# A change to a kernel

A Trainium2 kernel in raw Bass. Each change is traced through the code before it is run; then its result is given, and at the end why.

## The inputs

From the reference program:

~~~python
kernel_name = 'mk_xattn_ffn_d1_seqx_r4_51f25f'
~~~

The reference program's inputs, by name, type and shape:

~~~text
x: float32 [4, 512, 512]
itok_BxS_13_99985: int32 [4, 512]
ctx_2048: float32 [4, 512, 512]
L0_ffn_router_w: float32 [8, 512]
L0_ffn_wg: float32 [8, 512, 512]
L0_ffn_wu: float32 [8, 512, 512]
L0_ffn_wd: float32 [8, 512, 512]
~~~

## The kernel

This version passes the check below. Parts that the changes do not touch are left out, as marked.

~~~python
from contextlib import ExitStack
import concourse.bass as bass
from concourse import mybir
ALU = mybir.AluOpType
ACT = mybir.ActivationFunctionType
X = mybir.AxisListType.X
F32 = mybir.dt.float32
F32R = mybir.dt.float32r
BF16 = mybir.dt.bfloat16
F16 = mybir.dt.float16
I8 = mybir.dt.int8
I16 = mybir.dt.int16
I32 = mybir.dt.int32
U32 = mybir.dt.uint32
P = 128
N = 2048
D = 512
K = D // P
TILES = N // P
E1, E2 = 4, 8
B1 = TILES + E1 - 1
B2 = TILES + E2 - 1
MATS = 3 * E2
ID_STEP = 25000 // E1
EPS = 1e-5
QMAX = 127.0
CAP = N + P
FILLER_BLOCK = E2 * CAP
SCRATCH_ROWS = FILLER_BLOCK + P
ROW = D + 8
RSTD, INV, SCALE, NEG, TOKEN, CUBE, RATIO = range(D, D + 7)
BEYOND = 1.0e9
MASKED = 1 << 20
EARLY, EARLY_AFTER = 5, 14
FULL = 9
RUNS = 2 * E2 + 1
DVE_COLS = 512
FOLD = 5
LEFT, RIGHT = E2, E2 + D
WIDTH = D + 2 * E2
CR_TICK = FOLD - 1
SOLO = range(FOLD + 4, 16)
RING, ROWS = 5, 3
WARM_UP = (9, 3)
TICKS, STEPS = B1 + 1, B2 + 5
GROUPS = [range(0, 3), range(3, EARLY), range(EARLY, FULL), range(9, 11), range(11, 15), range(15, 19), range(19, B2)]
EXTRA = (21, 22)
ORDER = [m for m in range(MATS) if m not in EXTRA]
ABOVE = 2
assert len(ORDER) == TICKS + ABOVE
X_MATRIX = 19
X_USERS = range(RING - 1, B1, RING)
SUM_PIECES = 4
EXTRA_CUTS = (0, 704, 1376, 2048)
SCALE_PIECES = len(EXTRA_CUTS) - 1
FIRST_PIECE = (3, 11)
EXTRA_SUMS = {FIRST_PIECE[i] + j: (i, j) for i in range(2) for j in range(SUM_PIECES)}
EXTRA_TOTAL = {FIRST_PIECE[i] + SUM_PIECES: i for i in range(2)}
EXTRA_MEAN = {FIRST_PIECE[i] + SUM_PIECES + 1: i for i in range(2)}
EXTRA_SCALES = {FIRST_PIECE[i] + SUM_PIECES + 1 + j: (i, j) for i in range(2) for j in range(SCALE_PIECES)}
EXTRA_CUT = {FIRST_PIECE[i] + SUM_PIECES + 1 + SCALE_PIECES: i for i in range(2)}
def moe_program(nc, x_in, tokens_in, ctx_in, ctx_rows_in, router_in, weights_in, out):
    with ExitStack() as whole:
        stack = [whole]
        def sb(name, shape, dt):
            return stack[-1].enter_context(nc.sbuf_tensor(name, shape, dt))
        def sem(name):
            return whole.enter_context(nc.semaphore(name))
        x1_rows = nc.dram_tensor("x1_rows", [SCRATCH_ROWS, ROW], F32).ap()
        banks = whole.enter_context(nc.psum_tensor("banks", [P, 8 * D], F32))
        bank = [banks[:, i * D:(i + 1) * D] for i in range(8)]
        ternary = sb("ternary", [P, MATS * K * D], BF16)
        staged = [sb(f"staged{i}", [P, K * D], F32) for i in range(2)]
        x = [sb(f"x{i}", [P, D], F32) for i in range(RING - 1)]
        x = [tile[:, :] for tile in x]
        hT_hi = sb("hT_hi", [P, D], F32R)
        p = sb("p", [P, D], F32)
        pT_hi, pT_lo = sb("pT_hi", [P, D], F32R), sb("pT_lo", [P, D], F32R)
        row = [sb(f"row{i}", [P, ROW], F32) for i in range(ROWS)]
        squares = sb("squares", [P, D], F32)
        filler = sb("filler", [P, ROW], F32)
        ident = sb("ident", [P, P], F32)
        ident16 = sb("ident16", [P, P], BF16)
        before = sb("before", [P, P], F32)
        before16 = sb("before16", [P, P], BF16)
        from16 = sb("from16", [P, P], BF16)
        ones = sb("ones", [P, P], F32)
        ones16 = sb("ones16", [P, P], BF16)
        iota_i = sb("iota_i", [P, P], I32)
        part_of_block = iota_i[:, :].bitcast(F32)
        iota = sb("iota", [P, P], F32)
        iota16 = sb("iota16", [P, P], F16)
        half_powers = sb("half_powers", [P, 2], F32)
        minus_one = sb("minus_one", [P, B2], F32)
        token1 = sb("token1", [P, TILES], F32)
        token1_i = sb("token1_i", [P, TILES], I32)
        token_ids = sb("token_ids", [P, TILES], I32)
        at_least = sb("at_least", [P, (E1 + 1) * TILES], F32)
        member = sb("member", [P, E1 * TILES], F32)
        scan = sb("scan", [P, E1 * TILES], F32)
        earlier = sb("earlier", [P, E1 * TILES], F32)
        placed = sb("placed", [P, E1 * TILES], F32)
        place = sb("place", [P, TILES], F32)
        place_block = sb("place_block", [P, TILES], I32)
        place_row = sb("place_row", [P, TILES], F32)
        small = sb("small", [P, 7, E1], F32)
        started1 = sb("started1", [P, B1 * (E1 - 1)], F32)
        valid = sb("valid", [P, B1], U32)
        pad1 = sb("pad1", [P, B1], F32)
        gather1 = sb("gather1", [P, B1], I32)
        expert1_f = sb("expert1_f", [P, B1], F32)
        expert1 = sb("expert1", [P, B1], I32)
        router = sb("router", [P, K * E2], F32)
        router_sum = sb("router_sum", [P, E2], F32)
        abs_sum = sb("abs_sum", [P, 2 * len(ORDER)], F32)
        dump = sb("dump", [P, K * D // SUM_PIECES], BF16)
        extra_sum = sb("extra_sum", [P, 2 * SUM_PIECES], F32)
        fence = sb("fence", [P, 8], F32)
        w_mean = sb("w_mean", [P, MATS], F32)
        w_scale = sb("w_scale", [P, MATS], F32)
        stats = sb("stats", [P, 6], F32)
        moments = [sb(f"moments{i}", [P, 2], F32) for i in range(2)]
        var_eps = [sb(f"var_eps{i}", [P, 1], F32) for i in range(2)]
        rstd1 = [sb(f"rstd1_{i}", [P, 1], F32) for i in range(2)]
        ln2 = [sb(f"ln2_{i}", [P, 5], F32) for i in range(2)]
        best = sb("best", [P, 8], F32)
        own_logits = [sb(f"own_logits{i}", [P, E2], F32) for i in range(2)]
        summed = sb("summed", [P, E2], F32)
        best_at = sb("best_at", [P, 8], U32)
        onehot = [sb(f"onehot{i}", [P, E2], BF16) for i in range(2)]
        picked_rank = sb("picked_rank", [P, E2], F32)
        index_f = [sb(f"index_f{i}", [P, 1], F32) for i in range(2)]
        store_at = [sb(f"store_at{i}", [P, 1], I32) for i in range(ROWS)]
        ebase16 = sb("ebase16", [P, E2], BF16)
        early_full = sb("early_full", [P, E2], I32)
        expert_block = sb("expert_block", [P, E2], F32)
        early_first = sb("early_first", [P, E2 + 1], F32)
        early_capped = sb("early_capped", [P, E2 + 1], F32)
        early_left = sb("early_left", [P, E2], F32)
        taken_full_ends = sb("taken_full_ends", [P, 3 * E2], I32)
        late_first = sb("late_first", [P, RUNS], F32)
        early_reached, late_reached = sb("early_reached", [P, E2 + 2], F32), sb("late_reached", [P, RUNS + 2], F32)
        early_delta, late_delta = sb("early_delta", [P, E2 + 2], F32), sb("late_delta", [P, RUNS + 2], F32)
        expert_step = sb("expert_step", [P, RUNS], F32)
        in_run = [sb(f"in_run{i}", [P, RUNS], F32) for i in range(2)]
        picked = [sb(f"picked{i}", [P, RUNS + 2], F32) for i in range(2)]
        slot_block = [sb(f"slot_block{i}", [P, 2], F32) for i in range(2)]
        base = [sb(f"base{i}", [P, 1], I32) for i in range(2)]
        expert2 = [sb(f"expert2_{i}", [P, 1], I32) for i in range(2)]
        run_last = sb("run_last", [P, RUNS], F32)
        begins = sb("begins", [P, 1], F32)
        gu_mean, gud_mean = sb("gu_mean", [P, RUNS], F32), sb("gud_mean", [P, RUNS], F32)
        slot_means = [sb("slot_means0", [P, 2], F32), sb("slot_means1", [P, 3], F32)]
        spread = scan[:, 0:3 * (B2 - EARLY)]
        by_slot = [member[:, 0:2 * EARLY], sb("by_slot1", [P, 3 * (B2 - EARLY)], F32)]
        masked, late_token = earlier[:, 0:B2 - EARLY].bitcast(I32), sb("late_token", [P, B2 - EARLY], I32)
        step, cube = placed[:, 0:B2 - EARLY], placed[:, 32:32 + B2 - EARLY]
        cap_scale, down_size = sb("cap_scale", [P, B2], F32), sb("down_size", [P, B2], F32)
        least_max = sb("least_max", [P, B2], F32)
        out_scale = sb("out_scale", [P, B2], F32)
# ... lines 161 to 175 left out
        def spare(matrix, n, dt):
            first = matrix * K * D
            return ternary[:, first:first + n].bitcast(dt)
# ... lines 179 to 181 left out
        ctx_raw = [spare(16 + 2 * e, 2 * K * D, F32) for e in range(E1)]
        assert ORDER[-1] % 3 == 2
# ... lines 184 to 189 left out
        def beside(halves, first):
            return halves[:, :].rearrange("p (e k w) -> p e k w", e=E1, k=K)[:, :, :, first:first + E2]
        staged_early = [spare(8, 2 * K * D, F32), spare(10, 2 * K * D, F32)]
        x.append(spare(X_MATRIX, 2 * D, F32))
        assert ORDER[X_MATRIX] == X_MATRIX and (B1 - 1) % RING < RING - 1 and X_USERS[-1] + 2 < X_MATRIX - ABOVE
# ... lines 195 to 197 left out
        extra = ctx_raw[E1 - 1]
        def cols_of(slots, col, n=1):
            if slots[0] < EARLY:
                tile, first = staged[slots[0] // 3], slots[0] % 3
            else:
                tile, first = late_rows, slots[0] - EARLY
            if len(slots) == 1:
                return tile[:, first * ROW + col:first * ROW + col + n]
            three = tile[:, first * ROW:(first + len(slots)) * ROW].rearrange("p (s c) -> p s c", c=ROW)
# ... lines 207 to 225 left out
        def side(halves, k):
            return halves.rearrange("p (c t two) -> p c two t", two=2, t=P)[:, k // 2, k % 2, :]
# ... lines 228 to 246 left out
        extra_in, extra_abs_ready, extra_total_ready, extra_mean_ready, extra_scale_ready, extra_part = (
            sem(n) for n in ("extra_in", "extra_abs_ready", "extra_total_ready", "extra_mean_ready", "extra_scale_ready",
# ... lines 249 to 267 left out
        slots_ready, experts2_ready, blocks_ready = (sem(n) for n in ("slots_ready", "experts2_ready", "blocks_ready"))
# ... lines 269 to 276 left out
        d_ready, out_ready, out_done = sem("d_ready"), sem("out_ready"), sem("out_done")
# ... lines 278 to 282 left out
        def shared(i):
            return sum(j not in SOLO for j in range(i + 1))
        def sizes_of(group):
            early = group_of(EARLY) - 1
            return 3 * min(group, early) + 6 * max(group - early, 0)
        def norm2_at(b):
            return 7 * min(b, EARLY_AFTER + 1) + 5 * max(b - EARLY_AFTER - 1, 0)
        block = whole.enter_context(nc.Block())
        @block.sync
        def _(sp):
            sp.dma_start(token_ids[:, :], tokens_in).then_inc(token_in, 16)
            sp.dma_start(router[:, :], router_in).then_inc(router_landed, 16)
            def load_context(e):
                sp.dma_start(ctx_raw[e], ctx_in[e]).then_inc(ctx_in_sem[e], 16)
            def load_weights(i):
                if i in (2, 3):
                    sp.dma_start(staged_of(i), weights_in[ORDER[i]]).then_inc(staged_early_in[i - 2], 16)
                    return
                if i >= 4:
                    last = i - 4 if i < 6 else i - 2
                    sp.wait_ge(dve_part, shared(last))
                    sp.wait_ge(act_part, last + 1)
                sp.dma_start(staged_of(i), weights_in[ORDER[i]]).then_inc(staged_in[i % 2], 16)
            load_context(0)
            load_weights(0)
            load_context(1)
            load_weights(1)
            sp.wait_ge(gathering, 2)
            load_context(2)
            load_weights(2)
            load_weights(3)
            load_context(3)
            def load_rows(e):
                sp.wait_ge(ctx_lo_ready, (0, 0, 1, E1 - 1)[e]) if e > 1 else None
                sp.dma_start(ctx_rows[e], ctx_rows_in[e]).then_inc(ctx_rows_in_sem[e], 16)
            for i in range(4, len(ORDER)):
                load_weights(i)
                if i == 5:
                    load_rows(0)
                    load_rows(1)
                    load_rows(2)
                if i == 5:
                    sp.wait_ge(made, 12)
                    sp.dma_start(x1_rows[FILLER_BLOCK:SCRATCH_ROWS], filler[:, :]).then_inc(filler_out, 16)
                if i == 8:
                    heads = x1_rows[0:FILLER_BLOCK].rearrange("(e c) w -> c e w", c=CAP)
                    sp.dma_start(heads[0:P], filler[:, None, :].to_broadcast([P, E2, ROW])).then_inc(filler_out, 16)
                if i == FIRST_PIECE[0] + ABOVE + 1:
                    sp.wait_ge(ctx_lo_ready, E1)
                    sp.dma_start(extra, weights_in[EXTRA[0]]).then_inc(extra_in, 16)
                    load_rows(3)
                if i == FIRST_PIECE[1] + ABOVE + 1:
                    sp.wait_ge(extra_part, SCALE_PIECES)
                    sp.dma_start(extra, weights_in[EXTRA[1]]).then_inc(extra_in, 16)
            def load(s):
                first = sp.value_load(base[s >= EARLY][s:s + 1, 0:1], min_val=0, max_val=SCRATCH_ROWS - P)
                sp.dma_start(cols_of([s], 0, ROW), x1_rows[bass.ds(first, P)]).then_inc(x1_in[s], 16)
            sp.wait_ge(slots_ready, 1)
            for b in range(EARLY_AFTER - ROWS + 1, EARLY_AFTER + 1):
                sp.wait_ge(row_out[b % ROWS], landed(b))
            for s in range(EARLY):
                if s % 3 == 0:
                    sp.wait_ge(dve_part, shared(len(ORDER) - 2 + s // 3))
                    sp.wait_ge(act_part, len(ORDER) - 1 + s // 3)
                load(s)
            sp.wait_ge(slots_ready, 2)
            for b in range(B1 - ROWS, B1):
                sp.wait_ge(row_out[b % ROWS], landed(b))
            sp.wait_ge(y_ready, B1)
            sp.wait_ge(filler_out, 32)
            for s in range(EARLY, B2):
                load(s)
        @block.gpsimd
        def _(pool):
            last_token, last_place = pool.alloc_register("last_token"), pool.alloc_register("last_place")
            pool.reg_mov(last_token, N - 1)
            pool.reg_mov(last_place, SCRATCH_ROWS - 1)
            pool.iota(iota_i[:, :], [[1, P]], base=0, channel_multiplier=0).then_inc(made, 1)
            pool.iota(token1_i[:, :], [[P, TILES]], base=1, channel_multiplier=1).then_inc(made, 1)
            pool.memset(ones_wide, 1.0).then_inc(made, 1)
            pool.memset(before[:, :], 0.0).then_inc(made, 1)
            pool.memset(ones[:, :], 1.0).then_inc(made, 1)
            pool.wait_ge(made, 4)
            pool.affine_select(before[:, :], before[:, :], [[-1, P]], ALU.is_ge, 1.0, base=0,
                               channel_multiplier=1).then_inc(made, 1)
            pool.memset(ident[:, :], 0.0).then_inc(made, 1)
            pool.wait_ge(made, 7)
            pool.affine_select(ident[:, :], ident[:, :], [[-1, P]], ALU.not_equal, 1.0, base=0,
                               channel_multiplier=1).then_inc(made, 1)
            pool.wait_ge(iota_read, 1)
            pool.memset(part_of_block, 1.0 / P).then_inc(part_made, 1)
            pool.memset(half_powers[:, :], -0.5).then_inc(made, 1)
            pool.memset(minus_one[:, :], -1.0).then_inc(made, 1)
            pool.memset(expert_step[:, :], 1.0).then_inc(made, 1)
            pool.memset(filler[:, :], 1.0).then_inc(made, 1)
            pool.wait_ge(made, 11)
            pool.memset(expert_step[:, 0:1], 0.0).then_inc(made, 1)
            pool.memset(expert_step[:, E2:E2 + 1], 1.0 - E2).then_inc(made, 1)
            pool.memset(expert_step[:, 2 * E2:], 0.0).then_inc(made, 1)
            pool.memset(early_first[:, 0:1], 0.0).then_inc(made, 1)
            pool.memset(late_first[:, 0:1], float(EARLY)).then_inc(made, 1)
            for runs, reached, delta in ((E2, early_reached, early_delta), (RUNS, late_reached, late_delta)):
                pool.memset(reached[:, runs:runs + 1], 0.0).then_inc(made, 1)
                pool.memset(delta[:, runs:runs + 1], 0.0).then_inc(made, 1)
                pool.memset(delta[:, runs + 1:], 1.0).then_inc(made, 1)
            pool.memset(early_delta[:, 0:1], 0.0).then_inc(made, 1)
            pool.memset(gu_mean[:, 2 * E2:], 1.0).then_inc(made, 1)
            pool.memset(run_last[:, 2 * E2:], float(FILLER_BLOCK)).then_inc(made, 1)
            pool.memset(gud_mean[:, 2 * E2:], 1.0).then_inc(made, 1)
            for r in row:
                pool.memset(r[:, RATIO + 1:], 0.0).then_inc(made, 1)
            def gather(b):
                if not 0 <= b < B1:
                    return
                if b == RING - 1:
# ... lines 398 to 400 left out
                pool.indirect_dma_start(x[b % RING], None, x_in,
                                        bass.IndirectOffsetOnAxis(ap=gather1[:, b:b + 1], axis=0),
                                        bounds_check=last_token, oob_is_err=False).then_inc(x_in_sem[b % RING], 16)
            def high_halves(e):
                pool.wait_ge(ctx_lo_ready, e)
                pool.wait_ge(ctx_in_sem[e], 16)
                pool.tensor_copy(whole_chunks(ctx_hi, e), ctx_raw[e].rearrange("p (k d) -> p k d", k=K))\
# ... lines 408 to 476 left out
            def store(b):
# ... lines 478 to 481 left out
                pool.indirect_dma_start(x1_rows, bass.IndirectOffsetOnAxis(ap=store_at[b % ROWS][:, :], axis=0),
# ... lines 483 to 513 left out
            def factors_of(group):
# ... lines 515 to 517 left out
                first, n = (EARLY, B2 - EARLY) if late else (0, EARLY)
                gu, gud = (by_slot[late][:, i * n + slots[0] - first:i * n + slots[-1] + 1 - first, None] for i in (0, 1))
# ... lines 520 to 522 left out
                done = sizes_of(group - 1)
                cubes = cols_of(slots, CUBE)
                if late:
# ... lines 526 to 528 left out
                    pool.wait_ge(sizes, done + 1)
                    pool.tensor_tensor(cube[:, which], step[:, which], step[:, which], ALU.mult).then_inc(sizes, 1)
                    pool.wait_ge(sizes, done + 2)
                    pool.tensor_tensor(cube[:, which], cube[:, which], step[:, which], ALU.mult).then_inc(sizes, 1)
                    done += 3
                    pool.wait_ge(sizes, done)
# ... lines 535 to 537 left out
                pool.wait_ge(sizes, done + 1)
# ... lines 539 to 554 left out
            def scatter(b):
# ... lines 556 to 561 left out
                pool.indirect_dma_start(out, bass.IndirectOffsetOnAxis(ap=token, axis=0),
# ... lines 563 to 576 left out
            for u in range(STEPS):
                if 0 <= u - 1 < B2 - 1:
                    output_scale(u - 1)
                if 0 <= u - 4 < B2:
                    scatter(u - 4)
                if u == B2:
                    output_scale(B2 - 1)
                for group in range(1, len(GROUPS)):
                    if u == GROUPS[group][0] - 1:
                        factors_of(group)
            pool.wait_ge(out_done, 16 * B2)
        @block.scalar
        def _(act):
            act.preload_act_table(ACT.Silu)
            def high_halves(e):
                act.wait_ge(ctx_in_sem[e], 16)
                nc.scalar.activation(whole_chunks(ctx_hi, e), ctx_raw[e].rearrange("p (k d) -> p k d", k=K), ACT.Copy)\
                    .then_inc(ctx_hi_ready, 1)
            def sum_abs(i):
                if i >= len(ORDER):
                    return
                m = ORDER[i]
                if m == X_MATRIX:
                    act.wait_ge(x1_ready, X_USERS[-1] + 1)
                if m == 12:
                    act.wait_ge(crT_ready, E1 // 2)
                if m == 18:
                    act.wait_ge(logits_ready, FOLD)
                if m > EXTRA[1]:
                    act.wait_ge(extra_part, SCALE_PIECES * len(EXTRA))
                if i in (2, 3):
                    act.wait_ge(staged_early_in[i - 2], 16)
                else:
                    act.wait_ge(staged_in[i % 2], 16 * (i // 2 + (i < 2)))
                nc.scalar.activation(ternary[:, m * K * D:(m + 1) * K * D], staged_of(i), ACT.Abs,
                                     accum_out=abs_sum[:, 2 * i:2 * i + 1]).then_inc(abs_ready, 1)
            def scale_part(i):
                m, first = ORDER[i], 0 if i in SOLO else DVE_COLS
                act.wait_ge(w_scale_ready, i + 1)
                nc.scalar.activation(ternary[:, m * K * D + first:(m + 1) * K * D].bitcast(I16),
                                     staged_of(i)[:, first:], ACT.Copy, scale=w_scale[:, m:m + 1])\
                    .then_inc(act_part, 1)
            def sum_piece(x, j):
                n = K * D // SUM_PIECES
                act.wait_ge(extra_in, 16 * (x + 1))
                if x or j:
                    act.wait_ge(extra_abs_ready, SUM_PIECES * x + j)
                nc.scalar.activation(dump[:, :], extra[:, j * n:(j + 1) * n], ACT.Abs,
                                     accum_out=extra_sum[:, SUM_PIECES * x + j:SUM_PIECES * x + j + 1])\
                    .then_inc(extra_abs_ready, 1)
            def scale_piece(x, j):
                m, first, end = EXTRA[x], EXTRA_CUTS[j], EXTRA_CUTS[j + 1]
                act.wait_ge(extra_scale_ready, x + 1)
                if x == 0 and j == 0:
                    act.wait_ge(crT_ready, E1 // 2)
                if j == 0:
                    act.wait_ge(extra_abs_ready, SUM_PIECES * (x + 1))
                else:
                    act.wait_ge(extra_part, SCALE_PIECES * x + j)
                nc.scalar.activation(ternary[:, m * K * D + first:m * K * D + end].bitcast(I16),
                                     extra[:, first:end], ACT.Copy, scale=w_scale[:, m:m + 1])\
                    .then_inc(extra_part, 1)
            def evict_pT(b):
                if not 0 <= b < B1:
                    return
                act.wait_ge(pT_ready, b + 1)
                nc.scalar.activation(pT_hi[:, :], pT_ps[:, :], ACT.Copy).then_inc(pT_hi_ready, 1)
            def square(b):
                if not 0 <= b < B1:
                    return
                act.wait_ge(mean2_ready, b + 1)
                if b >= 1:
                    act.wait_ge(largest_ready, b)
                nc.scalar.activation(squares[:, :], row[b % ROWS][:, 0:D], ACT.Square,
                                     bias=row[b % ROWS][:, NEG:NEG + 1],
                                     accum_out=ln2[b % 2][:, 1:2]).then_inc(squares_ready, 1)
            def silu(b):
                if not 0 <= b < B1:
                    return
                act.wait_ge(a_ready, b + 1)
                act.wait_ge(rstd1_ready, b + 1)
                if b >= 1:
                    act.wait_ge(pT_ready, b)
                nc.scalar.activation(p[:, :], a_ps(b), ACT.Silu, scale=rstd1[b % 2][:, :]).then_inc(sil_ready, 1)
            def evict_x1T(b):
                if not 0 <= b < FOLD:
                    return
                act.wait_ge(x1T_ready, b + 1)
                if b >= 1:
                    act.wait_ge(logits_ready, b)
                else:
                    act.wait_ge(ctx_lo_ready, 2)
                nc.scalar.activation(x1T, x1T_ps[:, :], ACT.Copy).then_inc(x1T_copied, 1)
            def copy_cr(pair):
                act.wait_ge(cr_ready, pair + 1)
                if pair >= 1:
                    act.wait_ge(crT_ready, pair)
                nc.scalar.activation(crT, cr_ps, ACT.Copy).then_inc(cr_copied, 1)
            def evict_hT(b):
                if not 0 <= b < B1:
                    return
# ... lines 678 to 704 left out
            def evict_rT(b):
# ... lines 706 to 708 left out
                if b >= 2:
                    act.wait_ge(d_ready, b - 1)
# ... lines 711 to 718 left out
            def evict_last(half):
                act.wait_ge(rT_ps_ready, B2 + half)
                if half == 0:
                    act.wait_ge(d_ready, B2 - 2)
# ... lines 723 to 750 left out
            for t in range(2, TICKS):
                evict_pT(t - 1)
                if t == 2:
                    sum_abs(2 + ABOVE)
# ... lines 755 to 764 left out
                if t == B1 - 1:
                    scale_piece(*EXTRA_SCALES[t])
                    scale_part(t + ABOVE)
                    break
                scale_part(t + ABOVE)
                if t in EXTRA_SCALES:
                    scale_piece(*EXTRA_SCALES[t])
                sum_abs(t + 1 + ABOVE)
                if t in EXTRA_SUMS:
                    sum_piece(*EXTRA_SUMS[t])
            evict_pT(B1 - 1)
            sum_abs(B1 + ABOVE)
            square(B1 - 2)
            scale_part(B1 + ABOVE)
# ... lines 779 to 808 left out
        def _(dve):
# ... lines 810 to 858 left out
            for first, end in HOT_TILES:
                wide = [P, end - first, P]
                dve.tensor_tensor(row_hot[:, first:end, :], iota16[:, None, :].to_broadcast(wide),
                                  place_row[:, first:end, None].to_broadcast(wide), ALU.is_equal).then_inc(hot_ready, 1)
# ... lines 863 to 893 left out
            def low_half(e, part):
# ... lines 895 to 897 left out
                ins = dve.tensor_tensor(whole_chunks(ctx_lo, e)[:, two],
                                        ctx_raw[e].rearrange("p (k d) -> p k d", k=K)[:, two],
# ... lines 900 to 916 left out
                dve.tensor_tensor(low, made_of, high.bitcast(F32), ALU.subtract).then_inc(cr_halves_ready, 1)
            def keep_logits(b):
                if not FOLD <= b < B1:
                    return
                dve.wait_ge(sil_ready, b + 1)
                if b >= FOLD + 2:
                    dve.wait_ge(summed_ready, b - FOLD - 1)
                dve.tensor_copy(own_logits[b % 2][:, :], own_ps).then_inc(kept_ready, 1)
            def sum_logits(b):
                if not FOLD <= b < B1:
                    return
                dve.wait_ge(y_ready, b + 1)
                dve.wait_ge(kept_ready, b - FOLD + 1)
                if b > FOLD:
                    dve.wait_ge(choice_ready, b)
                dve.tensor_tensor(summed[:, :], carried_ps, own_logits[b % 2][:, :], ALU.add).then_inc(summed_ready, 1)
            def mean_of(i):
                m = ORDER[i]
                dve.wait_ge(mean_ready, i + 1)
                dve.tensor_scalar(w_mean[:, m:m + 1], mean_ps[:, 64 + 2 * i:65 + 2 * i], 1.0 / (D * D), EPS,
                                  ALU.mult, ALU.max).then_inc(w_mean_ready, 1)
            def scale_of(i):
                m = ORDER[i]
                dve.wait_ge(w_mean_ready, i + 1)
                dve.reciprocal(w_scale[:, m:m + 1], w_mean[:, m:m + 1]).then_inc(w_scale_ready, 1)
            def scale_part(i):
                if i in SOLO:
                    return
                m = ORDER[i]
                dve.wait_ge(w_scale_ready, i + 1)
                dve.tensor_scalar(ternary[:, m * K * D:m * K * D + DVE_COLS].bitcast(I16),
                                  staged_of(i)[:, 0:DVE_COLS], w_scale[:, m:m + 1], None, ALU.mult)\
                    .then_inc(dve_part, 1)
            def limit(m):
                cols = slice(m * K * D, (m + 1) * K * D)
                dve.tensor_scalar(ternary[:, cols], ternary[:, cols].bitcast(I16), 1.0, -1.0, ALU.min, ALU.max)\
                    .then_inc(cut_ready, 1)
            def cut(i):
                if i not in SOLO:
                    dve.wait_ge(dve_part, shared(i))
                dve.wait_ge(act_part, i + 1)
                limit(ORDER[i])
            def extra_total(x, i):
                dve.wait_ge(extra_abs_ready, SUM_PIECES * (x + 1))
                dve.tensor_reduce(abs_sum[:, 2 * i + 1:2 * i + 2], extra_sum[:, SUM_PIECES * x:SUM_PIECES * (x + 1)],
                                  X, ALU.add).then_inc(extra_total_ready, 1)
            def extra_mean(x, i):
                m = EXTRA[x]
                dve.tensor_scalar(w_mean[:, m:m + 1], mean_ps[:, 65 + 2 * i:66 + 2 * i], 1.0 / (D * D), EPS,
                                  ALU.mult, ALU.max).then_inc(extra_mean_ready, 1)
            def extra_scale(x):
                m = EXTRA[x]
                dve.wait_ge(extra_mean_ready, x + 1)
                dve.reciprocal(w_scale[:, m:m + 1], w_mean[:, m:m + 1]).then_inc(extra_scale_ready, 1)
            def extra_cut(x):
                dve.wait_ge(extra_part, SCALE_PIECES * (x + 1))
                limit(EXTRA[x])
            def moments_of(b):
                if not 0 <= b < B1:
                    return
                dve.wait_ge(x_in_sem[b % RING], 16 * (b // RING + 1))
                dve.bn_stats(stats[:, :], x[b % RING]).then_inc(stats_ready, 1)
            def aggregate(b):
                if not 0 <= b < B1:
                    return
                dve.wait_ge(stats_ready, b + 1)
                dve.bn_aggr(moments[b % 2][:, :], stats[:, :]).then_inc(moments_ready, 1)
            def variance(b):
                if not 0 <= b < B1:
                    return
                dve.wait_ge(moments_ready, b + 1)
                dve.tensor_scalar(var_eps[b % 2][:, :], moments[b % 2][:, 1:2], EPS, None, ALU.add)\
                    .then_inc(var_ready, 1)
            def normalise(b):
                if not 0 <= b < B1:
                    return
                dve.wait_ge(moments_ready, b + 1)
                if b >= 1:
                    dve.wait_ge(hT_ready, b)
                dve.tensor_scalar(h[:, :], x[b % RING], moments[b % 2][:, 0:1], None, ALU.subtract)\
                    .then_inc(h_ready, 1)
            def hT_rest(b):
                if not 0 <= b < B1:
                    return
                dve.wait_ge(hT_hi_ready, b + 1)
                dve.tensor_tensor(hT_lo[:, :], hT_ps[:, :], hT_hi[:, :].bitcast(F32), ALU.subtract)\
                    .then_inc(hT_lo_ready, 1)
            def gate(b):
# ... lines 1005 to 1017 left out
            def residual(b):
# ... lines 1019 to 1025 left out
                dve.scalar_tensor_tensor(row[b % ROWS][:, 0:D], y_of(b), 1.0, x[b % RING], ALU.mult,
                                         ALU.add, accum_out=ln2[b % 2][:, 0:1]).then_inc(x1_ready, 1)
# ... lines 1028 to 1033 left out
            def largest(b):
# ... lines 1035 to 1037 left out
                dve.tensor_scalar(squares[:, :], squares[:, :], 0.0, 1e-37, ALU.max, ALU.max,
                                  accum_out=ln2[b % 2][:, 3:4]).then_inc(largest_ready, 1)
# ... lines 1040 to 1062 left out
            def row_index(b):
# ... lines 1064 to 1068 left out
                dve.scalar_tensor_tensor(picked_rank[:, :], counts_ps, 1.0, onehot[b % 2][:, :], ALU.mult,
                                         ALU.mult, accum_out=index_f[b % 2][:, :]).then_inc(index_ready, 1)
# ... lines 1071 to 1075 left out
            def slot_tables(late, runs, reached, first, delta):
                one, pick = in_run[late], picked[late]
                after_links()
                next_link(dve.tensor_scalar(reached[:, 0:runs], first[:, 0:runs], token1[:, 0:1], None, ALU.is_lt))
# ... lines 1080 to 1099 left out
                dve.tensor_copy(expert2[late][:, :], slot_block[late][:, 1:2]).then_inc(experts2_ready, 1)
# ... lines 1101 to 1161 left out
            def mean_products():
# ... lines 1163 to 1166 left out
                dve.wait_ge(w_mean_ready, len(ORDER))
# ... lines 1168 to 1236 left out
            def output(b):
                if not 0 <= b < B2:
                    return
                dve.wait_ge(d_ready, b + 1)
# ... lines 1241 to 1280 left out
            def mean_and_scale(t):
                mean_of(t + ABOVE)
                if t in EXTRA_MEAN:
                    extra_mean(EXTRA_MEAN[t], t + ABOVE)
                scale_of(t + ABOVE)
                if t in EXTRA_MEAN:
                    extra_scale(EXTRA_MEAN[t])
            early, factors = early_slots(), mean_products()
            for t in range(2, TICKS):
                interlude = early if t == EARLY_AFTER + 3 else iter(())
                first, *second = chosen(t)
# ... lines 1292 to 1295 left out
                top_logits(first)
                negative_mean(t - 2)
                next(interlude, None)
                choice(first)
                next(interlude, None)
                one_hot(first)
# ... lines 1302 to 1334 left out
                scale_part(t + ABOVE)
                next(interlude, None)
                row_index(first)
# ... lines 1338 to 1348 left out
                if t in EXTRA_TOTAL:
                    extra_total(EXTRA_TOTAL[t], t + 1 + ABOVE)
                if t in EXTRA_CUT:
                    extra_cut(EXTRA_CUT[t])
                if 2 < t != B1 - 1:
                    cut(t + ABOVE - 1)
                if t == B1 - 2:
                    cut(t + ABOVE)
            cut(B1 - 1 + ABOVE)
            row_index(B1 - 2)
            extra_cut(EXTRA_CUT[B1])
            mean_of(B1 + ABOVE)
            scale_of(B1 + ABOVE)
            quantise(0)
            scale_part(B1 + ABOVE)
# ... lines 1364 to 1378 left out
            cut(B1 + ABOVE)
# ... lines 1380 to 1415 left out
        def _(pe):
# ... lines 1417 to 1425 left out
            def table_part(first, end):
                for t in range(first, end):
                    last = pe.matmul(bank[6][:, 0:B1], row_hot[:, t, :], block_hot[:, t, :],
                                     start=(t == 0), stop=(t == TILES - 1))
                return last
            for i, (first, end) in enumerate(HOT_TILES):
                pe.wait_ge(hot_ready, i + 1)
                last = table_part(first, end)
            last.then_inc(sort_pe, 1)
# ... lines 1435 to 1439 left out
            def transpose1(ps, src):
                for k in range(K):
                    last = pe.transpose(ps[:, k * P:(k + 1) * P], src[:, k * P:(k + 1) * P], ident[:, :])
                return last
            def product1(pieces, hi, lo, e, b=None, ahead=None):
                pairs = [(hi, ctx_hi), (hi, ctx_lo), (lo, ctx_hi)]
                for n, (left, right) in enumerate(pairs):
# ... lines 1447 to 1454 left out
                    for k in range(K):
                        for ps, first, columns in pieces:
                            last = pe.matmul(ps, left[:, k * P:(k + 1) * P],
                                             right[:, bass.ds(e * (K * WIDTH) + k * WIDTH + first, columns)],
                                             start=(n == 0 and k == 0), stop=(n == 2 and k == K - 1))
                return last
# ... lines 1461 to 1467 left out
            def cr_products(pair):
# ... lines 1469 to 1473 left out
                for i in range(2):
                    pe.wait_ge(ctx_rows_in_sem[2 * pair + i], 16)
                    for k in range(K):
                        for g in range(K):
                            last = pe.matmul(cr_ps[g * 32:(g + 1) * 32, i * P:(i + 1) * P],
# ... lines 1479 to 1481 left out
                last.then_inc(cr_ready, 1)
            def cr_transposes(pair):
                pe.wait_ge(cr_copied, pair + 1)
                pe.wait_ge(choice_ready, CR_TICK + pair - 1)
                for i in range(2):
                    last = pe.transpose(cr_ps[:, i * P:(i + 1) * P], crT[:, i * P:(i + 1) * P], ident[:, :])
                last.then_inc(crT_ready, 1)
            expert_of = {}
            def load_expert(b):
                if 0 <= b < B1:
                    expert_of[b] = pe.value_load(expert1[0:1, b:b + 1], min_val=0, max_val=E1 - 1)
            def sum_mean(i):
                t = i - ABOVE
                n = 2 if t in EXTRA_MEAN else 1
                pe.wait_ge(abs_ready, i + 1)
                if n == 2:
                    pe.wait_ge(extra_total_ready, EXTRA_MEAN[t] + 1)
                if i >= 1:
                    pe.wait_ge(w_mean_ready, i)
                pe.matmul(mean_ps[:, 64 + 2 * i:64 + 2 * i + n], ones[:, :], abs_sum[:, 2 * i:2 * i + n],
# ... lines 1502 to 1537 left out
            def second_product(b):
# ... lines 1539 to 1547 left out
                if b == B1 - 1:
                    pe.wait_ge(pT_hi_ready, B1)
                    def ahead(n):
                        if n == 1:
                            rank(B1 - 2)
                        if n == 2:
                            count_in(B1 - 2)
                            sum_mean(B1 + ABOVE)
# ... lines 1556 to 1565 left out
                pe.wait_ge(x1_ready, b + 1)
                if b >= 1:
                    pe.wait_ge(x1T_copied, b)
                transpose1(x1T_ps, row[b % ROWS]).then_inc(x1T_ready, 1)
            def logits(b):
                if not 0 <= b < FOLD:
                    return
                pe.wait_ge(x1T_copied, b + 1)
                if b >= 1:
                    pe.wait_ge(choice_ready, b)
                if b + 2 >= CR_TICK:
                    pe.wait_ge(cr_copied, min(b + 3 - CR_TICK, E1 // 2))
                if b + 2 > CR_TICK:
                    pe.wait_ge(cr_halves_ready, 2 * (b + 2 - CR_TICK))
                for k in range(K):
                    last = pe.matmul(logits_ps[:, 0:E2], x1T[:, k * P:(k + 1) * P],
                                     router[:, k * E2:(k + 1) * E2], start=(k == 0), stop=(k == K - 1))
                last.then_inc(logits_ready, 1)
            def rank(b):
                if not 0 <= b < B1:
                    return
                pe.wait_ge(onehot_ready, b + 1)
                if b > EARLY_AFTER:
                    pe.wait_ge(counts_read, 1)
                if b == B1 - 1:
                    pe.wait_ge(w_mean_ready, len(ORDER))
                pe.matmul(counts_ps, before16[:, :], onehot[b % 2][:, :], start=False, stop=True,
                          skip_group_check=True).then_inc(ranked, 1)
            def count_in(b):
                if not 0 <= b < B1:
                    return
                pe.wait_ge(index_ready, b + 1)
                pe.matmul(counts_ps, from16[:, :], onehot[b % 2][:, :], start=False, stop=True,
                          skip_group_check=True).then_inc(counted, 1)
            def transpose2(ps, src):
                for c in range(K // 2):
                    last = pe.transpose(ps[:, c * P:(c + 1) * P],
                                        src[:, 2 * c * P:2 * (c + 1) * P].bitcast(BF16), ident16[:, :])
                return last
            def product2(ps, left, e, kind, ahead=None):
                for k in range(K):
                    if k == K // 2 and ahead is not None:
                        ahead()
                    last = pe.matmul(ps[:, :], side(left[:, :], k),
                                     ternary[:, bass.ds(e * (3 * K * D) + (kind * K + k) * D, D)],
                                     start=(k == 0), stop=(k == K - 1))
                return last
            ffn_expert = {}
            def load_ffn_expert(b):
                if not 0 <= b < B2:
                    return
                if b in (0, EARLY):
                    pe.wait_ge(experts2_ready, 1 if b < EARLY else 2)
                ffn_expert[b] = pe.value_load(expert2[b >= EARLY][b:b + 1, 0:1], min_val=0, max_val=E2 - 1)
            def spread_means(late):
                if late:
                    pe.wait_ge(counts_read, 2)
                else:
                    pe.wait_ge(x1_ready, B1)
                pe.wait_ge(spread_ready, late + 1)
                n = 3 * (B2 - EARLY) if late else 2 * EARLY
                pe.matmul(by_slot_ps[late], ones[:, :], spread[:, 0:n], start=True, stop=True).then_inc(blocks_ready, 1)
            def transpose_q(b):
                if not 0 <= b < B2:
                    return
                pe.wait_ge(t8_ready, b + 1)
                if b >= 1:
                    pe.wait_ge(qT_ready, b)
                    if b == EARLY + 1:
                        pe.wait_ge(by_slot_ready, 2)
                else:
                    pe.wait_ge(hT_lo_ready, B1)
                transpose2(tT_ps, t8[b % 2]).then_inc(tT_ready, 1)
            def gate_product(b):
                if not 0 <= b < B2:
                    return
                pe.wait_ge(qT_ready, b + 1)
                if b >= 2:
                    pe.wait_ge(relu_ready, b - 1)
                if b == 0:
                    pe.wait_ge(cut_ready, MATS - 1)
                    pe.wait_ge(p_ready, B1)
                if b == 1:
                    pe.wait_ge(x1_ready, B1)
                product2(g_ps[b % 2], qT[b % 2], ffn_expert[b], 0).then_inc(g_ready, 1)
            def up_product(b):
                if not 0 <= b < B2:
                    return
# ... lines 1654 to 1677 left out
            def down_product(b):
# ... lines 1679 to 1694 left out
                product2(down_bank(b), rT[b % 2], ffn_expert[b], 2, ahead=ahead).then_inc(d_ready, 1)
# ... lines 1696 to 1715 left out
            for t in range(2, B1):
# ... lines 1717 to 1730 left out
                sum_mean(t + ABOVE)
# ... lines 1732 to 1784 left out
def kernel(x, itok_BxS_13_99985, ctx_2048, L0_ffn_router_w, L0_ffn_wg, L0_ffn_wu, L0_ffn_wd):
# ... lines 1786 to 1810 left out
    args = [nc.dram_tensor(name, a.shape, mybir.dt.from_np(a.dtype), kind="ExternalInput").ap()
            for name, a in arrays.items()]
    out = nc.dram_tensor("out_rows", (N, D), F32, kind="ExternalOutput").ap()
# ... lines 1814 to 1816 left out
~~~

## The check

Each version is built for the chip and then run in the instruction-level simulator with its race detector on. The run must end, and the outputs must be finite and agree with the reference within bounds. A version can fail by a data race, a semaphore race, a deadlock, NaN or inf, wrong values, a read of memory that it has not written, or a refusal by the build. The simulator fills memory that was never written with NaN and refuses most reads of bytes that still belong to an earlier tile.

## Change 1, to the kernel above

~~~diff
--- before.py
+++ after.py
@@ -352,6 +352,11 @@
             sp.wait_ge(filler_out, 32)
             for s in range(EARLY, B2):
                 load(s)
+            sp.wait_ge(experts2_ready, 2)
+            sp.wait_ge(d_ready, 4)
+            e = sp.value_load(expert2[1][B2-1:B2, 0:1], min_val=0, max_val=E2 - 1)
+            cp = sem("cp")
+            sp.dma_start(ctx_raw[0].bitcast(BF16)[:, 0:2048], ternary[:, bass.ds(e * (3 * K * D), 2048)]).then_inc(cp, 16)
         @block.gpsimd
         def _(pool):
             last_token, last_place = pool.alloc_register("last_token"), pool.alloc_register("last_place")
@@ -1606,8 +1611,11 @@
                 for k in range(K):
                     if k == K // 2 and ahead is not None:
                         ahead()
-                    last = pe.matmul(ps[:, :], side(left[:, :], k),
+                    pe.matmul(ps[0:64, :], side(left[:, :], k)[:, 0:64],
                                      ternary[:, bass.ds(e * (3 * K * D) + (kind * K + k) * D, D)],
+                                     start=(k == 0), stop=(k == K - 1))
+                    last = pe.matmul(ps[64:128, :], side(left[:, :], k)[:, 64:128],
+                                     ternary[:, kind*K*D+k*D:kind*K*D+k*D+D],
                                      start=(k == 0), stop=(k == K - 1))
                 return last
             ffn_expert = {}
~~~

### Trace

1. Hunk 1 extends the SP program after the late `load(s)` loop. It adds waits on `experts2_ready` 2 and `d_ready` 4, a `value_load` of `expert2[1][22:23]`, a new semaphore `cp`, and a DMA from `ternary[:, ds(e*6144, 2048)]` into `ctx_raw[0].bitcast(BF16)[:, 0:2048]`. Hunk 2 splits each `product2` matmul in two. Output rows 0:64 keep the expert-indexed weights, and rows 64:128 use `ternary[:, kind*K*D+k*D : ...+D]` with no `e`. It touches gate, up and down banks for every slot.

2. Are the waits in hunk 1 reachable? `experts2_ready` is incremented by `slot_tables`, and PE waits for 2 of it in `load_ffn_expert(EARLY)`. `d_ready` gets one increment per `down_product`, up to B2 = 16+8-1 = 23, so 4 is passed. All late loads were issued before these waits, so slots 5 to 22 do not depend on the new instructions. No cycle appears. The `value_load` reads partition 22 of `expert2[1]`, a [128,1] tile written by the `tensor_copy` that increments `experts2_ready`; that read is ordered.

3. Is the source written and in range? `e` is at most 7, so the last column is 7*6144+2048 = 45056, below 24*2048 = 49152. Gate matrices are 0, 3, ..., 21. PE at b = 0 does `pe.wait_ge(cut_ready, MATS - 1)`, that is 23 cuts, and the last cut is `cut(B1 + ABOVE)`, for ORDER[21] = 23, which is a down matrix. All gate matrices are cut before `d_ready` can reach 4, so the source read closes.

4. Where does the destination lie? `ctx_raw[e] = spare(16 + 2 * e, 2 * K * D, F32)`, and `spare` returns `ternary[:, first:first + n].bitcast(dt)` with first = 16*2048 = 32768 and n = 4096. Viewed as BF16 again, columns 0:2048 are ternary columns 32768:34816, which is matrix 16. Since product2 indexes `e*3 + kind`, matrix 16 is expert 5, kind 1: the up weights of expert 5. The context has long gone, but the ternary weights are live there.

5. Who reads matrix 16 after `d_ready` 4? `d_ready` = 4 means down products 0 to 3 are complete. The down products of slots 4 to 22 remain, and `up_product` reads `ternary[:, bass.ds(e*6144 + (K + k)*D, D)]` for k = 0..3. With e = 5 that is 30720+2048 = 32768 to 34816, exactly the DMA destination. The body of `up_product` is left out, but the `kind` arithmetic and matrix layout give the up matrix as e*3+1.

6. Does a slot of expert 5 remain? Early slots are 5, each holding a full block of 128 rows, so at most 640 of 2048 tokens are taken; 18 late slots serve the runs of all experts (RUNS = 17). Unless expert 5 has no tokens left after the early part, a late slot has e = 5. The input values are not printed, but such a remainder is very likely.

7. Does anything order that DMA write with the PE reads? The only increment after it is `cp`, and no instruction waits on `cp`. The PE's later waits are met by other engines' work, none of which follows this DMA. SP waits only for `d_ready` 4, so later up products are neither before nor after it. The two accesses hit the same SBUF bytes, a write against a read.

8. Hunk 2: are the operands legal? `side(left, k)` is [128, 128], its slice [:, 0:64] gives M = 64, and output `ps[0:64]` starts at partition 0; the second starts at 64, a legal column tile. Each output is 512 fp32, one bank. The Trainium skill's PSUM page says a starting matmul clears bits only in the quadrants it writes, so 0:64 (quadrants 0, 1) and 64:128 (quadrants 2, 3) accumulate independently with start at k = 0.

9. Is the completion increment sound? It is attached to the second matmul at k = 3, and the Trainium skill's TensorE page says matmuls complete in program order. That closes synchronisation inside the product.

10. Are the weights right? For e = 5, kind 0, k = 0 the first half reads column 30720 and the second reads column 0, which is expert 0. Rows 64 to 127 of every block whose expert is not 0 therefore get expert 0's FFN in all three products. That is finite and wrong for roughly half the tokens, found at the final comparison.

11. Weighing: hunk 2 is certain to give wrong values, but these are seen only after the run. Hunk 1 writes expert 5's live up weights by a DMA that nothing orders with the later up products, and the race detector meets that during the run. The forecast is a data race on ternary matrix 16 first, with wrong values behind it should the race go unreported.

Verdict before the run: it fails with a data race (chance of passing: 2 in 100).

### Result

The version failed with a data race.

~~~text
RaceCondition: Single-core race (core 0)
WRITE(ternary) without proper synchronization with prior op READ(ternary) which is PE instruction #1328, but this WRITE is only synchronized with PE instructions through #1317. The current op is SDMA packets on HWDGE queue of SP (qSPDynamicHW) engines 0,1,2,3,4,5,6,7,8,9,10,11,12,13,14,15 (#59 on engine 0).
Prior Instruction I-7397 :  PE Matmult out=[dt.float32@banks_set+1024:[[4096, 64], [1, 512]]] in=[dt.bfloat16@ternary_set:R[PE_tmp_7395][[49152, 128], [1, 512]], dt.bfloat16@qT1_set:[[512, 128], [2, 64]]] start_tensor_calc=True stop_tensor_calc=False tile_size=(128, 64) tile_position=(0, 0) 
Current Instruction I-483 :  SP DMACopy out=[dt.bfloat16@ternary_set+32768:[[49152, 128], [1, 2048]]] in=[dt.bfloat16@ternary_set:R[SP_tmp_481][[49152, 128], [1, 2048]]] queue=qSPDynamicHW mode=Copy oob_is_err=True cce_op=AluOpType.bypass single_packet=False ant_dge_precooked=False  update:S[cp]+=16
~~~

## Trying a fix

Steps 5, 7 and 10. I-483 writes `ternary` from 32768 against PE #1328, synchronised only through #1317. The repair must wait for all `B2` down products, finish `cp` with its semaphore scoped outside the block, and give step 10's second half the expert index.

~~~diff
--- before.py
+++ after.py
@@ -276,4 +276,5 @@
         r8_ready, rT_ps_ready, rT_ready = (sem(n) for n in ("r8_ready", "rT_ps_ready", "rT_ready"))
         d_ready, out_ready, out_done = sem("d_ready"), sem("out_ready"), sem("out_done")
+        cp = sem("cp")
         HOT_TILES = [(0, 6), (6, 12), (12, TILES)]
         def landed(b):
@@ -354,8 +355,8 @@
                 load(s)
             sp.wait_ge(experts2_ready, 2)
-            sp.wait_ge(d_ready, 4)
+            sp.wait_ge(d_ready, B2)
             e = sp.value_load(expert2[1][B2-1:B2, 0:1], min_val=0, max_val=E2 - 1)
-            cp = sem("cp")
             sp.dma_start(ctx_raw[0].bitcast(BF16)[:, 0:2048], ternary[:, bass.ds(e * (3 * K * D), 2048)]).then_inc(cp, 16)
+            sp.wait_ge(cp, 16)
         @block.gpsimd
         def _(pool):
@@ -1616,5 +1617,5 @@
                                      start=(k == 0), stop=(k == K - 1))
                     last = pe.matmul(ps[64:128, :], side(left[:, :], k)[:, 64:128],
-                                     ternary[:, kind*K*D+k*D:kind*K*D+k*D+D],
+                                     ternary[:, bass.ds(e * (3 * K * D) + (kind * K + k) * D, D)],
                                      start=(k == 0), stop=(k == K - 1))
                 return last
~~~

The last down product follows every up product in PE order, so `d_ready` at `B2` puts the copy after all reads of matrix 16. All late loads are issued before that wait, so no cycle arises. Both halves now read the same expert's weights. The remaining risks are a left-out PE line that changes the count of `d_ready`, and a hidden fault of the split matmuls in later slots; both look small. Chance of passing: 88 in 100.

The patched version was refused by the build.

~~~text
AssertionError: matmul with a register-addressed operand needs every operand at partition 0; out starts at partition 64
  line 1421, in moe_program: @block.tensor
  line 1751, in _: gate_product(0)
  line 1659, in gate_product: product2(g_ps[b % 2], qT[b % 2], ffn_expert[b], 0).then_inc(g_ready, 1)
  line 1618, in product2: last = pe.matmul(ps[64:128, :], side(left[:, :], k)[:, 64:128],
~~~

### A second try, on top of the first

The first try's patch fell short: the build refused it before the race could be checked again. Its new `bass.ds(e * ...)` made the second half's moving operand register-addressed, while change 1 puts that half at `ps[64:128, :]`; the message requires partition 0 for every operand. A row split and an expert index cannot both stand in the second matmul, and dropping `e` brings back step 10's wrong weights. The split must run along columns: two groups of `D // 2` columns over all 128 partitions. The Trainium skill's PSUM page says a starting matmul clears the written-bits of the whole bank on its quadrants, but leaves data. Column groups interleaved over `k`, each starting, would lose the first partial sum, so the first group must finish all `K` products before the second starts.

~~~diff
--- before.py
+++ after.py
@@ -1610,13 +1610,11 @@
                 return last
             def product2(ps, left, e, kind, ahead=None):
-                for k in range(K):
-                    if k == K // 2 and ahead is not None:
-                        ahead()
-                    pe.matmul(ps[0:64, :], side(left[:, :], k)[:, 0:64],
-                                     ternary[:, bass.ds(e * (3 * K * D) + (kind * K + k) * D, D)],
-                                     start=(k == 0), stop=(k == K - 1))
-                    last = pe.matmul(ps[64:128, :], side(left[:, :], k)[:, 64:128],
-                                     ternary[:, bass.ds(e * (3 * K * D) + (kind * K + k) * D, D)],
-                                     start=(k == 0), stop=(k == K - 1))
+                for first in (0, D // 2):
+                    for k in range(K):
+                        if first == 0 and k == K // 2 and ahead is not None:
+                            ahead()
+                        last = pe.matmul(ps[:, first:first + D // 2], side(left[:, :], k),
+                                         ternary[:, bass.ds(e * (3 * K * D) + (kind * K + k) * D + first, D // 2)],
+                                         start=(k == 0), stop=(k == K - 1))
                 return last
             ffn_expert = {}
~~~

Every operand now starts at partition 0, and both groups take the block's own expert. The second start clears bits only after the first sum is complete, so its data stays. `ahead` still runs once, before the first use of `k` 2, and the increment stays on the last matmul. The `d_ready` wait at `B2` has not yet been tested by a run; a left-out line that changes its count is the main remaining risk. Chance of passing: 87 in 100.

The patched version passed the check.

The run confirms that the column split builds and that all patches together end without a race and with right values; the patched version was not run on a chip. It cures both faults but gives up the row split and the copy's overlap with later slots. "must wait for all `B2` down products" is false: the last reader of matrix 16 is an up product, so the completion of the last up product would do. Nor was moving `cp` shown necessary. The second try's two rules are also too strict. The matmul without any split would meet the message too. By the PSUM page the column groups may be interleaved on the chip if only the first group's first matmul starts, since the second group's first matmul then finds its bits clear and overwrites. That the last down product comes after every up product rests on PE lines that are left out.

## Why change 1 failed

A write into an alias needs a wait that covers the last reader of the underlying bytes when that reader is on another engine. `spare` makes `ctx_raw` a view of `ternary`, and before the change nothing wrote a matrix after its cut, so for matrix 16 the PE's wait for 23 cuts on `cut_ready` was enough. The runs add a second rule: a matmul operand addressed by a register needs every operand, the output included, at partition 0.

A chip could be harmed too. SP and PE run independently, and the copy replaces expert 5's up weights with gate weights of the loaded expert while later slots may still need them.

The trace in hindsight. The forecast was right. Steps 4, 5 and 7 decided it: the alias, the 19 down products still to come, with most gate and up products (how far those run ahead is not printed), and no ordering beyond `d_ready` 4. The message gives the weight address of the reported read only as a register, but a read that meets the write at 32768:34816 is a read of matrix 16, so it is an up product of expert 5, as step 5 expected. Step 5 took `up_product` from the arithmetic because its body is left out. Step 6 guessed that expert 5 has a late slot, and step 7 relied on PE waits partly left out. The wrong weights of step 10 were never reached by the check; the patched version does not have them. Step 8 found the row split legal, and the build took it while the second half's weights had a fixed address; it refused the split once they were addressed by a register.

To carry over. When a copy is added into an old scratch view, resolve the view to its base tensor and columns, and check that the copy's waits cover the last reader of those columns, not just an early count such as `d_ready` 4 of 23.
